# A change to a kernel

A Trainium2 kernel in raw Bass. Each change is traced through the code before it is run; then its result is given, and at the end why.

## The inputs

From the reference program:

~~~python
kernel_name = 'mk_flamingo_gated_d4_seqx_r8_2cd954'
~~~

The reference program's inputs, by name, type and shape:

~~~text
x: float32 [32, 64, 256]
ctx_2048: float32 [32, 64, 256]
mask_BxS2_bk0: bool [32, 64]
g_xattn: float32 [4]
g_ffn: float32 [4]
L0_ffn_gate_w: float32 [8, 256]
L0_ffn_w1: float32 [8, 256, 176]
L0_ffn_w3: float32 [8, 256, 176]
L0_ffn_w2: float32 [8, 176, 256]
L0_ffn_sw1: float32 [256, 352]
L0_ffn_sw3: float32 [256, 352]
L0_ffn_sw2: float32 [352, 256]
L1_xattn_Wq: float32 [256, 256]
L1_xattn_Wg: float32 [256, 256]
L1_xattn_bg: float32 [256]
L1_xattn_Wkv: float32 [512, 256]
L1_xattn_Wo: float32 [256, 256]
L1_ffn_router_w: float32 [8, 256]
L1_ffn_gate_w: float32 [8, 512, 256]
L1_ffn_up_w: float32 [8, 512, 256]
L1_ffn_down_w: float32 [8, 256, 512]
L2_xattn_Wq: float32 [256, 256]
L2_xattn_Wk: float32 [64, 256]
L2_xattn_Wv: float32 [64, 256]
L2_xattn_Wfc: float32 [256, 256]
L2_xattn_bfc: float32 [256]
L2_ffn_W1: float32 [7, 256, 256]
L2_ffn_Wg: float32 [7, 256, 256]
L2_ffn_W2: float32 [7, 256, 256]
L2_ffn_Ws1: float32 [256, 256]
L2_ffn_Wsg: float32 [256, 256]
L2_ffn_Ws2: float32 [256, 256]
L2_ffn_gate_w: float32 [256, 7]
L2_ffn_gate_b: float32 [7]
L2_ffn_biases: float32 [7]
L3_xattn_decay: float32 []
L3_xattn_W_in: float32 [256, 256]
L3_xattn_b_in: float32 [256]
L3_xattn_W_out: float32 [256, 256]
L3_xattn_b_out: float32 [256]
L3_xattn_gamma: float32 [256]
L3_xattn_beta: float32 [256]
L3_ffn_w1: float32 [1024, 256]
L3_ffn_w2: float32 [256, 1024]
~~~

## The kernel

This version passes the check below. Parts that the changes do not touch are left out, as marked.

~~~python
from contextlib import ExitStack
import numpy as np
import concourse.bass as bass
from concourse import mybir
ACT = mybir.ActivationFunctionType
ALU = mybir.AluOpType
AX = mybir.AxisListType
F32 = mybir.dt.float32
F32R = mybir.dt.float32r
BF16 = mybir.dt.bfloat16
F16 = mybir.dt.float16
I32 = mybir.dt.int32
# ... lines 13 to 16 left out
D = 256
DC = D // P
BATCH, SEQ = 32, 64
TOK = BATCH * SEQ
TILES = TOK // P
BT = 4
# ... lines 23 to 40 left out
def build_program(nc, io):
    ctx = ExitStack()
    with ctx:
# ... lines 44 to 49 left out
        X = sb("resid", [P, TILES, D])
        ident = sb("ident", [P, P])
# ... lines 52 to 61 left out
        ln_rstd = sb("ln_rstd", [P, TILES])
# ... lines 63 to 80 left out
        bank = [ctx.enter_context(nc.psum_tensor(f"bank{i}", [P, 512], F32)) for i in range(8)]
# ... lines 82 to 109 left out
        class Phase:
# ... lines 111 to 115 left out
            def of(self, names):
                assert len(names.split()) <= len(self.all)
                return self.all[:len(names.split())]
        early, late = Phase("early", 27), Phase("late", 32)
# ... lines 120 to 141 left out
        const_set, gates_set, ident_set = sem("const_set"), sem("gates_set"), sem("ident_set")
# ... lines 143 to 171 left out
        def make_norm(sublayer, parts=None, split=None, turn=0):
# ... lines 173 to 204 left out
            def vector_rest(dve, i, at=0):
                for c in range(DC):
                    dve.wait_ge(n.hi, (n.first_tp + i) * DC + c + 1)
                    dve.tensor_tensor(flat(xlo[:, c:c + 1, ds(i * BLK, BLK)]), bank[at + c][:, :],
                                      flat(xhi[:, c:c + 1, ds(i * BLK, BLK)]).bitcast(F32),
                                      ALU.subtract).then_inc(n.lo, 1)
# ... lines 211 to 229 left out
        scan.loaded, scan.masks, scan.keep, scan.chain = sems("scan", "loaded masks keep chain")
        scan.strip = sb("scan_strip", [P, 2 * BATCH - 2])
        scan.totals = sb("scan_totals", [1, BATCH])
        def make_scan():
# ... lines 234 to 240 left out
            def gpsimd(pool):
                pool.memset(of_row, 0.0).then_inc(scan.masks, 1)
                for h in range(2):
                    pool.wait_ge(scan.masks, 1 + h)
                    pool.affine_select(out=of_row, in_=of_row, compare_op=ALU.not_equal, fill=1.0,
                                       base=1 - SEQ * (h + 1), pattern=[[1, SEQ]], channel_multiplier=1).then_inc(scan.masks, 1)
# ... lines 247 to 250 left out
            def vector_powers(dve):
                dve.wait_ge(scan.keep, 1)
                dve.wait_ge(scan.masks, 3)
# ... lines 254 to 278 left out
        RING = 4
# ... lines 280 to 287 left out
        def layer0_attention(before, done):
# ... lines 289 to 294 left out
            low_max, bias, total, inv, scale = lay(RING), lay(2), lay(RING), lay(2), lay(2)
# ... lines 296 to 312 left out
            def gpsimd(pool):
# ... lines 314 to 322 left out
                for i in range(BLOCKS):
                    pool.wait_ge(norm.stat, (i + 1) * 2 * BT)
# ... lines 325 to 330 left out
            def scalar(act):
                scalar_in(act, 0, 0)
                def step(t, k):
                    j = k % 2
                    if inside(t - 2):
# ... lines 336 to 338 left out
                        act.activation(probT[:, j, :], TURN[j][:, 0:P], ACT.Copy, scale=gates[:, 0:1]).then_inc(s.probT, 1)
# ... lines 340 to 354 left out
            def vector(dve):
                def stats(i):
# ... lines 357 to 359 left out
                    for k in range(BT):
                        t = i * BT + k
                        dve.wait_ge(norm.stat, i * 2 * BT + BT)
                        dve.bn_aggr(ln_mv[:, t, :], ln_stat[:, t, :]).then_inc(norm.stat, 1)
                def masks():
# ... lines 365 to 373 left out
                def step(t, k):
# ... lines 375 to 378 left out
                    if inside(t):
# ... lines 380 to 382 left out
                        dve.tensor_reduce(low_max[:, k:k + 1], SCORE[j][:, 0:P], AX.X, ALU.max, negate=True).then_inc(s.soft, 1)
# ... lines 384 to 386 left out
                    if inside(t):
                        dve.wait_ge(s.soft, t * SOFT + 1)
                        dve.tensor_scalar(bias[:, j:j + 1], low_max[:, k:k + 1], D ** -0.5, None, ALU.mult).then_inc(s.soft, 1)
                    if inside(t - 2):
                        dve.wait_ge(s.sums, t * 2 - 3)
                        dve.scalar_tensor_tensor(scale[:, j:j + 1], low_max[:, k2:k2 + 1], BARRED / 16, inv[:, j:j + 1], ALU.is_lt, ALU.mult).then_inc(s.sums, 1)
                        dve.wait_ge(s.out, t - 1)
                        dve.wait_ge(s.sums, t * 2 - 2)
                        dve.scalar_tensor_tensor(x_tile(t - 2), OUT[j][:, 0:D], scale[:, j:j + 1], x_tile(t - 2), ALU.mult, ALU.add).then_inc(done, 1)
# ... lines 396 to 409 left out
            def tensor(pe):
                tensor_in(pe, 0, 0)
                def step(t, k):
# ... lines 413 to 425 left out
                    if inside(t - 1):
                        hold(pe, s.exp, t)
                        pe.transpose(TURN[1 - j][:, 0:P], prob[:, 1 - j, :], ident[:, :]).then_inc(s.probT_ps, 1)
# ... lines 429 to 438 left out
        def make_router(name, use, lay, experts, w_rows, dram_w, dram_b=None, dram_bias=None):
# ... lines 440 to 469 left out
            def vector_weights(dve):
# ... lines 471 to 481 left out
                dve.tensor_tensor(w_lo[:, :, 0:E], src, w_hi[:, :, 0:E].bitcast(F32), ALU.subtract).then_inc(r.w, 1)
# ... lines 483 to 514 left out
        gated_sems = sems("gated", "raw raw_late zeroed shared hi lo hi0 lo0 kept0 kept1 shift mask ranks chain which")
# ... lines 516 to 518 left out
        def make_ternary():
# ... lines 520 to 567 left out
            def vector(dve, i, op):
# ... lines 569 to 573 left out
                else:
                    dve.wait_ge(below_there, 6 * i + 2 * m + h + 1)
                    dve.scalar_tensor_tensor(to, src, above[:, m, n:n + 1], to, ALU.is_gt, ALU.subtract).then_inc(tern, 1)
# ... lines 577 to 628 left out
        IN_RING, OUT_RING, AHEAD_IN = 7, 4, 4
# ... lines 630 to 646 left out
        def make_sorter(E, K, NT, EACH, use, gate, router, small, lay, p, rows, columns, biased, everywhere=False):
# ... lines 648 to 680 left out
            def vector_choose(dve, between=lambda x: None):
                link = links[0]
                dve.wait_ge(router.kept, router.all_kept)
                if biased:
                    link(dve.tensor_tensor(logits, logits, router.bias_in[:, 0:1, :].to_broadcast([P, TILES, E]), ALU.add))
                    link(dve.tensor_reduce(best, logits, AX.X, ALU.max))
                    dve.tensor_tensor(logits, logits, over_experts(best), ALU.subtract).then_inc(router.soft, 1)
# ... lines 688 to 708 left out
                if not biased:
                    dve.tensor_tensor(ex[:, 1:K, :], peak[:, 1:K, :], peak[:, 0:1, :].to_broadcast([P, K - 1, TILES]), ALU.subtract).then_inc(router.soft, 1)
# ... lines 711 to 756 left out
            def vector_slots(dve):
# ... lines 758 to 769 left out
                dve.tensor_tensor(o.token, slot, pad, ALU.subtract).then_inc(p.slots, 1)
# ... lines 771 to 852 left out
        def sorted_experts(name, sublayer, split, turn, gate, before, done, g, experts, top, inner, shared_inner, router_args, at,
# ... lines 854 to 930 left out
            shift = lay(TILES)
# ... lines 932 to 936 left out
            def scalar_norm(act, i):
                act.wait_ge(p.shift, i + 1)
                if i >= 2:
                    act.wait_ge(p.kept[i % 2], 16 * (i // 2))
                for k in range(BT):
                    t = i * BT + k
                    act.activation(through[i % 2][:, k, :], X[:, t, :], ACT.Identity, scale=ln_rstd[:, t:t + 1],
                                   bias=shift[:, t:t + 1]).then_inc(norm.xn, 1)
            def vector_shift(dve, i):
                tiles = slice(i * BT, (i + 1) * BT)
                dve.wait_ge(norm.rstd, sublayer * TILES + (i + 1) * BT)
                dve.scalar_tensor_tensor(shift[:, tiles], ln_mv[:, tiles, 0], -1.0, ln_rstd[:, tiles], ALU.mult, ALU.mult).then_inc(p.shift, 1)
# ... lines 949 to 1019 left out
            def gpsimd(pool):
                pool.wait_ge(*before)
                pool.sem_clear(early.range)
                router.gpsimd(pool)
                for i in range(BLOCKS):
                    pool.wait_ge(norm.stat, sublayer * 2 * TILES + (i + 1) * 2 * BT)
# ... lines 1026 to 1035 left out
                pool.tensor_tensor(slo[:, :], raw_s, shi[:, :].bitcast(F32), ALU.subtract).then_inc(p.lo0, 1)
                for n in range(STAGES):
                    e = ORDER[n]
                    pool.wait_ge(p.hi, HIGH_PARTS * (n + 1))
                    for h in range(LOW_PARTS):
                        here = slice(e * EACH + h * EACH // LOW_PARTS, e * EACH + (h + 1) * EACH // LOW_PARTS)
                        pool.tensor_tensor(rlo[:, here], staging[:, n % STAGES, h * EACH // LOW_PARTS:(h + 1) * EACH // LOW_PARTS],
                                           rhi[:, here].bitcast(F32), ALU.subtract).then_inc(p.lo, 1)
# ... lines 1044 to 1063 left out
                for j in range(NT):
                    pool.wait_ge(s.lo, j + 1)
                    if j == 0:
                        pool.sem_clear(late.range)
# ... lines 1068 to 1073 left out
            def scalar(act):
                act.wait_ge(*before)
# ... lines 1076 to 1101 left out
                for j in range(NT + 2):
# ... lines 1103 to 1115 left out
                    if j >= 2:
# ... lines 1117 to 1120 left out
                        act.activation(y_out[:, i % OUT_RING, :], bank[6 + i % 2][:, 0:D], ACT.Copy,
                                       scale=got[:, i % IN_RING, D + 1:D + 2]).then_inc(s.out, 1)
# ... lines 1123 to 1132 left out
            def vector_choose(dve):
# ... lines 1134 to 1151 left out
                dve.tensor_tensor(ex[:, 1:K, :], peak[:, 1:K, :], peak[:, 0:1, :].to_broadcast([P, K - 1, TILES]), ALU.subtract).then_inc(router.soft, 1)
# ... lines 1153 to 1187 left out
            def vector_low_weights(dve, n):
                here = slice(ORDER[n] * EACH, (ORDER[n] + 1) * EACH)
                dve.wait_ge(p.hi, HIGH_PARTS * (n + 1))
                dve.tensor_tensor(rlo[:, here], staging[:, n % STAGES, :], rhi[:, here].bitcast(F32), ALU.subtract).then_inc(p.lo_late, 1)
            def vector_low(dve, j):
                dve.wait_ge(s.hi, j + 1)
                dve.tensor_copy(dest[:, j:j + 1], got[:, j % IN_RING, D:D + 1])
                dve.tensor_tensor(xT_lo[:, j % 2].rearrange("p c n -> p (c n)"), bank[j % 2][:, 0:DC * P],
                                  xT_hi[:, j % 2].rearrange("p c n -> p (c n)").bitcast(F32), ALU.subtract).then_inc(s.lo, 1)
            def vector(dve):
                dve.wait_ge(*before)
                for i in range(BLOCKS):
                    for t in range(i * BT, (i + 1) * BT):
                        next_stat(dve, t)
                    dve.wait_ge(norm.stat, sublayer * 2 * TILES + i * 2 * BT + BT)
                    for t in range(i * BT, (i + 1) * BT):
                        dve.bn_aggr(ln_mv[:, t, :], ln_stat[:, t, :]).then_inc(norm.stat, 1)
# ... lines 1205 to 1213 left out
                for u in range(UNITS):
# ... lines 1215 to 1220 left out
                    dve.tensor_tensor(whole_lo[0:m, u % 2, :], act_s[0:m, u % 2, :], whole_hi[0:m, u % 2, :].bitcast(F32),
                                      ALU.subtract).then_inc(p.alo, 1)
# ... lines 1223 to 1231 left out
                for j in range(NT + 1):
# ... lines 1233 to 1237 left out
                    if j >= 1:
# ... lines 1239 to 1241 left out
                        dve.tensor_tensor(aT_lo[0:KR, i % 2].rearrange("p c n -> p (c n)"), bank[4 + i % 2][0:KR, 0:DC * P],
                                          aT_hi[0:KR, i % 2].rearrange("p c n -> p (c n)").bitcast(F32), ALU.subtract).then_inc(s.alo, 1)
# ... lines 1244 to 1246 left out
                for c in range(TILES // 2 + 1):
                    if c < TILES // 2:
                        dve.wait_ge(s.pair, c + 1)
                        dve.tensor_tensor(flat(X[:, 2 * c:2 * c + 2, :]), flat(X[:, 2 * c:2 * c + 2, :]), two(c, 0), ALU.add).then_inc(s.acc, 1)
# ... lines 1251 to 1254 left out
                dve.sem_inc(done, TILES)
# ... lines 1256 to 1303 left out
            def tensor(pe):
                pe.wait_ge(*before)
# ... lines 1306 to 1417 left out
        def layer1_attention(before, done):
# ... lines 1419 to 1421 left out
            AUG = P + HC
# ... lines 1423 to 1428 left out
            summary = lay(2, 2, DC, AUG)
            gate, scaled = lay(2, D), lay(2, D)
# ... lines 1431 to 1469 left out
            def gpsimd(pool):
# ... lines 1471 to 1480 left out
                pool.wait_ge(*before)
# ... lines 1482 to 1486 left out
            def scalar(act):
# ... lines 1488 to 1493 left out
                def step(t, k):
# ... lines 1495 to 1503 left out
                    if inside(t):
                        act.wait_ge(s.keyq_ps, t + 1)
                        act.activation(neg[:, j, :], KEYQ[:, :], ACT.Relu, scale=-1.0).then_inc(s.neg, 1)
                        act.wait_ge(s.neg, t + 1)
                        act.activation(grown[:, j, :], neg[:, j, :], ACT.Exp, scale=-1.0).then_inc(s.grown, 1)
                        act.wait_ge(s.val_ps, t + 1)
                        act.activation(values[:, j, :, 0:P], VAL[:, 0:D].rearrange("p (c e) -> p c e", c=DC), ACT.Copy).then_inc(s.values, 1)
                        act.activation(gate[:, j, :], VAL[:, D:2 * D], ACT.Tanh, scale=0.5).then_inc(s.gate, 1)
# ... lines 1512 to 1514 left out
            def vector_bias(dve):
# ... lines 1516 to 1526 left out
                dve.scalar_tensor_tensor(bias_parts, bias_part[:, 2, :], ident[0:3, 2:3], bias_parts, ALU.mult, ALU.add).then_inc(s.parts, 1)
            def vector(dve):
                dve.wait_ge(*before)
# ... lines 1530 to 1535 left out
                def step(t, k):
# ... lines 1537 to 1550 left out
                    if inside(t - 2):
                        dve.wait_ge(s.out, t - 1)
                        dve.scalar_tensor_tensor(x_tile(t - 2), OUT[:, D:2 * D], gates[:, 1:2], x_tile(t - 2), ALU.mult, ALU.add).then_inc(done, 1)
# ... lines 1554 to 1583 left out
            def tensor(pe):
# ... lines 1585 to 1592 left out
                pe.wait_ge(*before)
# ... lines 1594 to 1653 left out
        quant_sems = sems("quant", "chain scale shifted tp turned")
        def make_quant(use, lay, scratch, dst):
            n = Names()
            n.chain, n.scale, n.shifted, n.tp, n.turned = quant_sems
# ... lines 1658 to 1661 left out
            def vector(dve, norm, i, tiles):
# ... lines 1663 to 1665 left out
                dve.tensor_reduce(peak, tiles[:, :, :], AX.X, ALU.max, apply_absolute_value=True).then_inc(n.chain, 1)
# ... lines 1667 to 1669 left out
                dve.reciprocal(rate[:, block], n.step[:, block]).then_inc(n.scale, 1)
                dve.wait_ge(n.scale, g + 1)
# ... lines 1672 to 1684 left out
            def scalar(act, i):
                act.wait_ge(n.tp, n.first + i + 1)
                for c in range(DC):
                    act.activation(dst[:, c, i * BLK:(i + 1) * BLK], bank[6 + c][:, :], ACT.Copy, bias=-MAGIC).then_inc(n.turned, 1)
# ... lines 1689 to 1693 left out
        def layer1_experts(before, done):
# ... lines 1695 to 1753 left out
            shift, peak_x, step, rate_x, square = lay(TILES), lay(BT), lay(TILES), lay(TILES), lay(BT)
# ... lines 1755 to 1780 left out
            def gpsimd(pool):
                pool.wait_ge(*before)
                pool.sem_clear(late.range)
# ... lines 1784 to 1803 left out
            def scalar_norm(act, i):
                act.wait_ge(p.shift, i + 1)
# ... lines 1806 to 1808 left out
                for k in range(BT):
                    t = i * BT + k
                    act.activation(through[i % 2][:, k, :], X[:, t, :], ACT.Identity, scale=ln_rstd[:, t:t + 1],
                                   bias=shift[:, t:t + 1]).then_inc(norm.xn, 1)
# ... lines 1813 to 1831 left out
            def scalar_shift(act, j):
# ... lines 1833 to 1835 left out
                act.activation(shifted[:, j % 2, :], prod[:, j % 4, :], ACT.Copy, scale=rate[:, j:j + 1], bias=MAGIC).then_inc(s.shifted, 1)
            def scalar_back(act, j):
# ... lines 1838 to 1840 left out
                act.activation(wholeT[:, j % 2, :], bank[5 + j % 2][:, :], ACT.Copy, bias=-MAGIC).then_inc(s.wholeT, 1)
            def scalar_out(act, j):
# ... lines 1843 to 1846 left out
                act.activation(y_out[:, j % OUT_RING, :], bank[7][:, 0:D], ACT.Copy, scale=out_scale[:, j:j + 1]).then_inc(s.out, 1)
            def scalar(act):
                act.wait_ge(*before)
# ... lines 1850 to 1877 left out
            def vector_shift(dve, i):
                tiles = slice(i * BT, (i + 1) * BT)
                dve.wait_ge(norm.rstd, 3 * TILES + (i + 1) * BT)
                dve.scalar_tensor_tensor(shift[:, tiles], ln_mv[:, tiles, 0], -1.0, ln_rstd[:, tiles], ALU.mult, ALU.mult).then_inc(p.shift, 1)
# ... lines 1882 to 1885 left out
            def vector_rows(dve, i):
# ... lines 1887 to 1901 left out
                dve.tensor_scalar(row_out[:, i % 2, :, 0:D // 2].bitcast(BF16), rounded[:, i % 2, :, :], MAGIC, None, ALU.subtract).then_inc(p.rowed, 1)
# ... lines 1903 to 1921 left out
            def vector_tile(dve, link, j):
# ... lines 1923 to 1934 left out
                dve.tensor_reduce(peak[:, j:j + 1], prod[:, j % 4, :], AX.X, ALU.max, apply_absolute_value=True).then_inc(s.peak, 1)
# ... lines 1936 to 1941 left out
            def vector(dve):
                dve.wait_ge(*before)
# ... lines 1944 to 1966 left out
                dve.sem_inc(done, TILES)
# ... lines 1968 to 2013 left out
            def tensor(pe):
                pe.wait_ge(*before)
# ... lines 2016 to 2051 left out
        def layer2_attention(before, done):
# ... lines 2053 to 2062 left out
            AUG = 16
# ... lines 2064 to 2075 left out
            bias = lay(D)
# ... lines 2077 to 2123 left out
            def early_vector(dve):
# ... lines 2125 to 2130 left out
                dve.tensor_scalar(bias, raw_b, gates[:, 2:3], None, ALU.mult).then_inc(s.bias, 1)
# ... lines 2132 to 2140 left out
            def gpsimd(pool):
# ... lines 2142 to 2152 left out
                def biased(h):
                    for e in range(PT):
                        t = h * PT + e
                        pool.wait_ge(norm.xn, norm.first * BT + t + 1)
                        pool.tensor_tensor(x_tile(t), x_tile(t), bias, ALU.add).then_inc(s.biased, 1)
# ... lines 2158 to 2166 left out
                pool.wait_ge(*before)
                pool.sem_clear(early.range)
                norm.gpsimd_stats(pool)
                pool.wait_ge(s.bias, 1)
# ... lines 2171 to 2197 left out
            def scalar(act):
# ... lines 2199 to 2218 left out
                def step(i, x):
                    if inside(i, x, UNITS):
                        act.wait_ge(s.shifted, i * ROUND + x + 1)
                        act.activation(prob[:, x % 2, :], score[:, x % 2, :], ACT.Exp, scale=HD ** -0.5).then_inc(s.exp, 1)
# ... lines 2223 to 2246 left out
            def tensor_summary(pe):
# ... lines 2248 to 2256 left out
                for j, w in enumerate((raw_in, raw_out)):
                    for c in range(DC):
                        for a in range(DC):
                            tp = pe.transpose(bank[j][:, c * D + a * P:c * D + (a + 1) * P], w[:, a, c * P:(c + 1) * P], ident[:, :])
                tp.then_inc(weight.turned, 1)
                pe.wait_ge(m.kept, 1)
                for c in range(DC):
                    tp = pe.transpose(bank[6][:, D + c * BATCH:D + (c + 1) * BATCH], pooled_rows[:, c * P:(c + 1) * P], ident[0:BATCH, 0:BATCH])
# ... lines 2265 to 2280 left out
            def vector(dve):
                dve.wait_ge(*before)
# ... lines 2283 to 2286 left out
                def step(i, x):
# ... lines 2288 to 2290 left out
                    if inside(i, x, UNITS):
# ... lines 2292 to 2294 left out
                        dve.tensor_reduce(top[:, x % 2, :], got, AX.X, ALU.max).then_inc(s.top, 1)
# ... lines 2296 to 2298 left out
                        dve.tensor_tensor(score[:, x % 2, :].rearrange("p (g k) -> p g k", g=GROUPS), got,
                                          top[:, x % 2, :].unsqueeze(2).to_broadcast([P, GROUPS, SEQ]), ALU.subtract).then_inc(s.shifted, 1)
# ... lines 2301 to 2308 left out
                    if x % 4 == 2 and inside(i, x - 10, UNITS):
# ... lines 2310 to 2312 left out
                        dve.scalar_tensor_tensor(x_tile(t), OUT[:, 2 * P:2 * P + D], gates[:, 2:3], x_tile(t), ALU.mult, ALU.add).then_inc(done, 1)
                        hold(dve, done, before[1] + t + 1)
                        next_stat(dve, t)
                over_units(dve, step, 10)
            def tensor_context(pe, h, at):
# ... lines 2318 to 2322 left out
                for c in range(DC):
                    for e in range(PT):
                        tp = pe.transpose(IN[:, (c * PT + e) * P:(c * PT + e + 1) * P], ctx_in[:, at * PT + e, c * P:(c + 1) * P], ident[:, :])
                tp.then_inc(s.ctx_ps, 1)
            def tensor_tokens(pe, h, at):
# ... lines 2328 to 2333 left out
                for c in range(DC):
                    for e in range(PT):
                        tp = pe.transpose(IN[:, (c * PT + e) * P:(c * PT + e + 1) * P], xn[:, at * PT + e, c * P:(c + 1) * P], ident[:, :])
# ... lines 2337 to 2371 left out
            def tensor(pe):
                pe.wait_ge(s.fold, 2 * DC)
                for c in range(DC):
                    for a in range(DC):
                        pe.transpose(bank[0][:, c * D + a * P:c * D + (a + 1) * P], raw_q[:, a, c * P:(c + 1) * P], ident[:, :])
                for m in range(2):
                    for a in range(DC):
                        pe.transpose(bank[1][:, m * D + a * P:m * D + (a + 1) * P], fold_f[:, a, m, :], ident[:, :])
                for j, w in enumerate((raw_k, raw_v)):
                    for c in range(DC):
                        at = (j * DC + c) * GD
                        tp = pe.transpose(bank[2][:, at:at + GD], w[0:GD, c * P:(c + 1) * P], ident[0:GD, 0:GD])
# ... lines 2384 to 2392 left out
                def step(i, x):
                    if inside(i, x - 1, UNITS):
# ... lines 2395 to 2399 left out
                        for c in range(SC):
                            mm = pe.matmul(READ[c * 2 * AUG:(c + 1) * 2 * AUG, pair * P:(pair + 1) * P], vblk[:, slot, c, :],
                                           probT[:, (x - 1) % 2, c * P:(c + 1) * P], start=True, stop=True, skip_group_check=True)
                        if pair == PAIRS - 1:
                            mm.then_inc(s.readT_ps, 1)
                    if inside(i, x, UNITS):
                        hold(pe, s.exp, i * ROUND + x + 1)
                        for c in range(SC):
                            tp = pe.transpose(TURN[:, c * P:(c + 1) * P], prob[:, x % 2, c * P:(c + 1) * P], ident[:, :])
# ... lines 2409 to 2411 left out
                    if x % 4 == 1 and inside(i, x - 5, UNITS):
                        t = nth(i, x - 5, TILE_U)
                        hold(pe, s.readT, 2 * nth(i, x - 5, TILE_U) + 2)
                        if not isinstance(t, int) or t:
                            hold(pe, done, before[1] + t)
                        for j in range(2):
                            for m in range(PAIRS):
                                at = (j * PAIRS + m) * P
                                tp = pe.transpose(OUT[:, at:at + P], readT[:, j, m * P:(m + 1) * P], ident[:, :])
                        tp.then_inc(s.read, 1)
                    if x % 4 == 3 and inside(i, x - 7, UNITS):
                        hold(pe, s.att, nth(i, x - 7, TILE_U) + 1)
                        for j in range(2):
                            tp = pe.transpose(OUT[:, j * P:(j + 1) * P], attended[:, j], ident[:, :])
# ... lines 2426 to 2435 left out
        def layer2_experts(before, done):
# ... lines 2437 to 2449 left out
            (
                p.raw, p.raw_late, _, p.shared, p.hi, p.lo, p.hi0, p.lo0, p.kept0, p.kept1, p.shift,
# ... lines 2452 to 2458 left out
            ) = early.of("up1 up2 silu hid ahi alo down hot "
# ... lines 2460 to 2499 left out
            shift = lay(TILES)
# ... lines 2501 to 2517 left out
            def gpsimd_weights(pool, e):
# ... lines 2519 to 2525 left out
                for h in range(PIECES):
                    here, there = slice(e * EACH + h * PIECE, e * EACH + (h + 1) * PIECE), slice(h * PIECE, (h + 1) * PIECE)
                    pool.wait_ge(p.hi, e * PIECES + h + 1)
                    pool.tensor_tensor(rlo[:, here], staging[:, e % STAGES, there], rhi[:, here].bitcast(F32), ALU.subtract).then_inc(p.lo, 1)
# ... lines 2530 to 2536 left out
            def sync(sp):
                router.sync(sp)
                sp.wait_ge(*before)
# ... lines 2540 to 2547 left out
            def gpsimd(pool):
                pool.wait_ge(*before)
                pool.sem_clear(late.range)
# ... lines 2551 to 2553 left out
                pool.tensor_tensor(slo[:, :], raw_s[:, :], shi[:, :].bitcast(F32), ALU.subtract).then_inc(p.lo0, 1)
                def low(u):
                    pool.wait_ge(p.ahi, u + 1)
                    pool.tensor_tensor(whole_lo[:, u % 2, :], act_s[:, u % 2, :], whole_hi[:, u % 2, :].bitcast(F32),
                                       ALU.subtract).then_inc(p.alo, 1)
# ... lines 2559 to 2578 left out
            def scalar_norm(act, i):
                act.wait_ge(p.shift, i + 1)
                if i >= 2:
                    act.wait_ge(p.kept[i % 2], 16)
                for k in range(BT):
                    t = i * BT + k
                    act.activation(through[i % 2][:, k, :], X[:, t, :], ACT.Identity, scale=ln_rstd[:, t:t + 1],
                                   bias=shift[:, t:t + 1]).then_inc(norm.xn, 1)
# ... lines 2587 to 2591 left out
            def scalar(act):
                act.wait_ge(*before)
# ... lines 2594 to 2642 left out
            def vector_low(dve, j):
                dve.wait_ge(s.hi, j + 1)
                dve.tensor_tensor(xT_lo[:, j % 2].rearrange("p c n -> p (c n)"), bank[j % 2][:, 0:DC * P],
                                  xT_hi[:, j % 2].rearrange("p c n -> p (c n)").bitcast(F32), ALU.subtract).then_inc(s.lo, 1)
# ... lines 2647 to 2652 left out
            def vector_shared(dve, b):
                dve.wait_ge(p.down, (b + 1) * IC)
                for k in range(BT):
                    t = b * BT + k
                    dve.scalar_tensor_tensor(X[:, t, :], bank[4 + k // 2][:, k % 2 * D:k % 2 * D + D], GATE, X[:, t, :],
                                             ALU.mult, ALU.add).then_inc(p.acc, 1)
            def vector(dve):
                dve.wait_ge(*before)
                norm.vector_means(dve)
                for i in range(BLOCKS):
                    dve.wait_ge(norm.rstd, norm.all_there - TILES + (i + 1) * BT)
                    tiles = slice(i * BT, (i + 1) * BT)
                    dve.scalar_tensor_tensor(shift[:, tiles], ln_mv[:, tiles, 0], -1.0, ln_rstd[:, tiles], ALU.mult, ALU.mult).then_inc(p.shift, 1)
# ... lines 2666 to 2691 left out
                for j in range(NT + 1):
# ... lines 2693 to 2697 left out
                    if j >= 1:
                        i = j - 1
                        dve.wait_ge(s.ahi, i + 1)
                        dve.tensor_tensor(aT_lo[:, i % 2].rearrange("p c n -> p (c n)"), bank[4 + i % 2][:, 0:IC * P],
                                          aT_hi[:, i % 2].rearrange("p c n -> p (c n)").bitcast(F32), ALU.subtract).then_inc(s.alo, 1)
# ... lines 2703 to 2707 left out
                dve.sem_inc(done, TILES)
# ... lines 2709 to 2720 left out
            def tensor_down(pe, u):
                b, q = divmod(u, IC)
                hold(pe, p.alo, u + 1)
                for k in range(BT):
# ... lines 2725 to 2727 left out
                    for a, w in ((whole_hi, shi), (whole_hi, slo), (whole_lo, shi)):
                        mm = pe.matmul(bank[4 + k // 2][:, k % 2 * D:k % 2 * D + D], a[:, u % 2, k * P:(k + 1) * P], down_w(w, q),
                                       start=q == 0 and k % 2 == 0 and n == 0, stop=q == IC - 1 and n == 2, skip_group_check=True)
                        n += 1
                mm.then_inc(p.down, 1)
            def tensor_in(pe, j):
# ... lines 2734 to 2736 left out
                for c in range(DC):
                    tp = pe.transpose(bank[j % 2][:, c * P:(c + 1) * P], got[:, j % GATHERS, c * P:(c + 1) * P], ident[:, :])
                tp.then_inc(s.in_ps, 1)
            def tensor(pe):
                pe.wait_ge(*before)
# ... lines 2742 to 2770 left out
                for j in range(NT + 2):
# ... lines 2772 to 2784 left out
                    if 1 <= j <= NT:
# ... lines 2786 to 2789 left out
                        for c in range(IC):
                            tp = pe.transpose(bank[4 + i % 2][:, c * P:(c + 1) * P], act32[:, i % 2, c * P:(c + 1) * P], ident[:, :])
# ... lines 2792 to 2807 left out
        def make_whole_weights():
# ... lines 2809 to 2845 left out
            def vector_means(dve):
# ... lines 2847 to 2849 left out
                link(dve.tensor_reduce(w.mean, all_sums.rearrange("p (q m) -> p m q", m=2), AX.X, ALU.add))
# ... lines 2851 to 2853 left out
            def vector_op(m, op):
                def step(dve):
# ... lines 2856 to 2858 left out
                    elif op == 1:
                        link(dve.tensor_scalar(tern[:, m, :], v, MAGIC, -1.0, ALU.subtract, ALU.max))
# ... lines 2861 to 2863 left out
            w.vector_steps = [vector_means] + [vector_op(m, op) for m in range(2) for op in range(3)]
            def tensor_turn(pe):
                for q in range(4):
                    m, half = divmod(q, 2)
                    pe.wait_ge(whole.tern, was.tern + m + 1)
                    for j in range(IC):
                        at = j * D + half * P if m == UP else (j % 2) * I + (half * IC // 2 + j // 2) * P
                        tp = pe.transpose(bank[q][:, :].bitcast(BF16)[:, j * P:(j + 1) * P], tern[:, m, at:at + P], identb[:, :])
                    tp.then_inc(whole.w_tp, 1)
            def scalar_keep(act):
                for q in range(4):
                    act.wait_ge(whole.w_tp, was.w_tp + q + 1)
                    to = w.up[:, q, :] if q < 2 else flat(w.down[:, q % 2 * IC // 2:(q % 2 + 1) * IC // 2, :])
                    act.activation(to, bank[q][:, :].bitcast(BF16), ACT.Copy).then_inc(whole.w, 1)
            w.sync, w.scalar_size, w.sync_sizes, w.tensor_turn, w.scalar_keep = sync, scalar_size, sync_sizes, tensor_turn, scalar_keep
            return w
        whole_weights = Names()
        def layer3_attention(before, done):
            whole_weights.made = make_whole_weights()
            whole = whole_weights.made
            lay = Layout()
            lay.at = whole.small
            summary = router_rows["f0"][0:BATCH, :]
            stat, mean_var, var_eps, rstd, shift = lay(TILES, 6), lay(TILES, 2), lay(TILES), lay(TILES), lay(TILES)
# ... lines 2888 to 2901 stand in the diff
                sp.dma_start(affine[:, 0, :], io["L3_xattn_gamma"].partition_broadcast(P)).then_inc(weight.loaded, 16)
                sp.dma_start(affine[:, 1, :], io["L3_xattn_beta"].partition_broadcast(P)).then_inc(weight.loaded, 16)
            def vector_affine(dve):
                dve.wait_ge(weight.loaded, was.loaded + 16 * 2)
                dve.tensor_scalar(gain, affine[:, 0, :], gates[:, 3:4], None, ALU.mult).then_inc(s.affine, 1)
                dve.tensor_scalar(offset, affine[:, 1, :], gates[:, 3:4], None, ALU.mult).then_inc(s.affine, 1)
            layer3_lead.sync, layer3_lead.sync_sizes, layer3_lead.scalar_size = lead_sync, whole.sync_sizes, whole.scalar_size
            layer3_lead.vector_steps = whole.vector_steps + [vector_affine]
            def sync(sp):
                pass
            def gpsimd(pool):
                pool.memset(spread, 0.0).then_inc(s.masks, 1)
                pool.wait_ge(s.masks, 1)
                at = spread.rearrange("r k (h t) -> r k h t", h=2)
                pool.affine_select(out=at, in_=at, compare_op=ALU.not_equal, fill=1.0, base=0,
                                   pattern=[[2, TILES], [1, 2], [0, SEQ]], channel_multiplier=-1).then_inc(s.masks, 1)
                pool.wait_ge(*before)
                norm.gpsimd_stats(pool)
                pool.wait_ge(s.affine, 2)
                def block(i):
                    hold(pool, s.normed, i * BT + BT)
                    tiles = X[:, ds(i * BT, BT), :]
                    pool.tensor_tensor(tiles, tiles, offset.unsqueeze(1).to_broadcast([P, BT, D]), ALU.add).then_inc(s.offset, 1)
                    hold(pool, s.stat, i * 2 * BT + 2 * BT)
                    at = ds(i * BT, BT)
                    pool.tensor_scalar(var_eps[:, at], mean_var[:, at, 1], LN_EPS, 1.0, ALU.add, ALU.mult).then_inc(s.rstd, 1)
                    hold(pool, s.rstd, i * 2 + 1)
                    pool.tensor_tensor(rstd[:, at], var_eps[:, at], neg_half[:, 0:BT], ALU.pow).then_inc(s.rstd, 1)
                for i in range(BLOCKS):
                    block(i)
            def scalar(act):
# ... lines 2933 to 2939 stand in the diff
            def vector(dve):
                dve.wait_ge(*before)
                norm.vector_means(dve)
                def shifts(i):
                    tiles = slice(i * BT, (i + 1) * BT)
                    dve.wait_ge(norm.rstd, norm.all_there - TILES + (i + 1) * BT)
                    dve.scalar_tensor_tensor(shift[:, tiles], ln_mv[:, tiles, 0], -1.0, ln_rstd[:, tiles], ALU.mult, ALU.mult).then_inc(s.affine, 1)
                def sums(i):
# ... lines 2948 to 2959 stand in the diff
                        dve.bn_aggr(mean_var[:, t, :], stat[:, t, :]).then_inc(s.stat, 1)
                def outputs(i):
                    dve.wait_ge(s.rstd, i * 2 + 2)
                    dve.wait_ge(s.offset, i + 1)
# ... lines 2964 to 2974 stand in the diff
                    for k in range(BT):
                        dve.wait_ge(norm.stat, 7 * 2 * TILES + i * 2 * BT + k + 1)
                        dve.bn_aggr(ln_mv[:, i * BT + k, :], ln_stat[:, i * BT + k, :]).then_inc(norm.stat, 1)
                shifts(0)
                shifts(1)
                for i in range(BLOCKS + 1):
                    if i < BLOCKS:
                        sums(i)
                    if i + 2 < BLOCKS:
                        shifts(i + 2)
                    if i:
                        outputs(i - 1)
            def tensor(pe):
# ... lines 2988 to 3000 stand in the diff
            I = 1024
            IC = I // P
            HALF = I // 2
            UP = 0
            weights = whole_weights.made
            up_w, down_w, out_factor = weights.up, weights.down, weights.out_factor
            lay = Layout()
            lay.at = weights.free
            norm = make_norm(7)
            gelu_scale, shift = lay(TILES), lay(TILES)
            hidden, shifted, wholeT = lay(2, I), lay(2, I), lay(2, I, dt=BF16)
            xqT = lay(DC, TOK, dt=BF16)
            quant = make_quant(0, lay, flat(shifted), xqT)
            peak, unit, rate, out_scale = lay(2), lay(2), lay(2), lay(BT)
            s = Names()
            (
                s.raw, s.size, s.total, s.chain, s.ternary, s.tern, s.shifted, s.w_tp, s.w, s.up, s.relu, s.once,
                s.prod, s.peak, s.pair, s.rate, s.turned, s.wholeT, s.down, s.acc
            ) = whole_sems
            was = whole_used
            stored = sem("stored")
            through = (xn, ctx_sb)
            def sync(sp):
                with sp.Fori(0, BLOCKS) as i:
                    sp.wait_ge(s.acc, was.acc + i * BT + BT)
                    sp.dma_start(block_of(io["out"], i), X[:, ds(i * BT, BT), :]).then_inc(stored, 16)
                sp.wait_ge(stored, 16 * BLOCKS)
            def gpsimd(pool):
                for i in range(BLOCKS):
                    pool.wait_ge(norm.stat, 7 * 2 * TILES + (i + 1) * 2 * BT)
                    norm.gpsimd_rstd(pool, i)
            def scalar_norm(act, i):
# ... lines 3033 to 3035 left out
                for k in range(BT):
                    t = i * BT + k
                    act.activation(through[i % 2][:, k, :], X[:, t, :], ACT.Identity, scale=ln_rstd[:, t:t + 1],
                                   bias=shift[:, t:t + 1]).then_inc(norm.xn, 1)
            def vector_offset(dve, i):
                tiles = slice(i * BT, (i + 1) * BT)
                dve.wait_ge(norm.rstd, norm.all_there - TILES + (i + 1) * BT)
                dve.scalar_tensor_tensor(shift[:, tiles], ln_mv[:, tiles, 0], -1.0, ln_rstd[:, tiles], ALU.mult, ALU.mult).then_inc(s.chain, 1)
            def scalar_gelu(act, T, k):
                act.wait_ge(s.up, was.up + T + 1)
                act.wait_ge(s.shifted, was.shifted + T - 1)
                for h in range(2):
                    act.activation(hidden[:, k % 2, h * HALF:(h + 1) * HALF], bank[2 * (k % 2) + h][:, :], ACT.Gelu,
                                   scale=gelu_scale[:, ds(T, 1)]).then_inc(s.relu, 1)
            def scalar_back(act, T, k):
                act.wait_ge(s.turned, was.turned + T + 1)
                for h in range(2):
                    act.activation(wholeT[:, k % 2, h * HALF:(h + 1) * HALF], bank[4 + h][:, :], ACT.Copy, bias=-MAGIC).then_inc(s.wholeT, 1)
            def vector_peak(dve, T, k):
                j = slice(k % 2, k % 2 + 1)
                dve.wait_ge(s.relu, was.relu + T * 2 + 2)
                dve.tensor_reduce(peak[:, j], hidden[:, k % 2, :], AX.X, ALU.max, apply_absolute_value=True).then_inc(s.peak, 1)
# ... lines 3058 to 3079 left out
            def tensor_turn(pe, T, k):
                hold(pe, s.shifted, was.shifted + T + 1)
                for c in range(IC):
                    tp = pe.transpose(bank[4 + c // 4][:, c % 4 * P:(c % 4 + 1) * P], shifted[:, k % 2, c * P:(c + 1) * P], ident[:, :])
# ... lines 3084 to 3096 left out
            def scalar(act):
# ... lines 3098 to 3107 left out
                def step(i, more):
                    for k in range(BT):
                        T = i * BT + k
# ... lines 3111 to 3114 left out
            def vector(dve):
                dve.wait_ge(*before)
# ... lines 3117 to 3125 left out
                def step(i, more):
                    for k in range(BT):
                        T = i * BT + k
# ... lines 3129 to 3138 left out
                dve.sem_inc(done, TILES)
            def tensor(pe):
# ... lines 3141 to 3147 left out
                def step(i, more):
                    for k in range(BT):
                        T = i * BT + k
# ... lines 3151 to 3158 left out
        done = sem("done")
        makers = [layer0_attention, layer0_experts, layer1_attention, layer1_experts,
                  layer2_attention, layer2_experts, layer3_attention, layer3_experts]
        sublayers = [make((done, j * TILES), done) for j, make in enumerate(makers)]
# ... lines 3163 to 3217 left out
~~~

## The check

Each version is built for the chip and then run in the instruction-level simulator with its race detector on. The run must end, and the outputs must be finite and agree with the reference within bounds. A version can fail by a data race, a semaphore race, a deadlock, NaN or inf, wrong values, a read of memory that it has not written, or a refusal by the build. The simulator fills memory that was never written with NaN and refuses most reads of bytes that still belong to an earlier tile.

## Change 1, to the kernel above

~~~diff
--- before.py
+++ after.py
@@ -2888,14 +2888,16 @@
             affine, gain, offset = lay(2, D), lay(D), lay(D)
             assert lay.at <= whole.free, lay.at
             lay.at = whole.free
-            y = lay(TILES, D)
-            scaled = lay(2, BT, D)
+            normed = lay(TILES, D)
             spread = lay(TILES, P)[0:BATCH]
+            SUMS = 8
             norm = make_norm(6)
+            def y(t):
+                return bank[4 + t % SUMS // 2][:, t % 2 * D:t % 2 * D + D]
             s = Names()
             (
-                s.masks, s.spread, s.normed, s.y, s.stat, s.rstd, s.affine, s.offset, s.scaled
-            ) = late.of("masks spread normed y stat rstd affine offset scaled")
+                s.masks, s.spread, s.normed, s.stat, s.rstd, s.affine, s.offset, s.scaled
+            ) = late.of("masks spread normed stat rstd affine offset scaled")
             was = count_weights(loaded=16 * 2, turned=0, ready=0)
             def lead_sync(sp):
                 whole.sync(sp)
@@ -2933,7 +2935,7 @@
                 def norm_block(i):
                     act.wait_ge(s.affine, 3 + i)
                     for t in range(i * BT, (i + 1) * BT):
-                        act.activation(y[:, t, :], X[:, t, :], ACT.Identity, scale=ln_rstd[:, t:t + 1], bias=shift[:, t:t + 1]).then_inc(s.normed, 1)
+                        act.activation(normed[:, t, :], X[:, t, :], ACT.Identity, scale=ln_rstd[:, t:t + 1], bias=shift[:, t:t + 1]).then_inc(s.normed, 1)
                 for i in range(BLOCKS):
                     norm_block(i)
                 whole.scalar_keep(act)
@@ -2948,12 +2950,7 @@
                     for k in range(BT):
                         t = i * BT + k
                         dve.wait_ge(s.spread, t // 2 + 1)
-                        dve.wait_ge(s.normed, t + 1)
-                        dve.tensor_tensor(y[:, t, :], y[:, t, :], bank[6 + k // 2][:, k % 2 * D:k % 2 * D + D], ALU.add).then_inc(s.y, 1)
-                    for k in range(BT):
-                        t = i * BT + k
-                        dve.wait_ge(s.y, t + 1)
-                        dve.bn_stats(stat[:, t, :], y[:, t, :]).then_inc(s.stat, 1)
+                        dve.bn_stats(stat[:, t, :], y(t)).then_inc(s.stat, 1)
                     for k in range(BT):
                         t = i * BT + k
                         dve.wait_ge(s.stat, i * 2 * BT + k + 1)
@@ -2964,11 +2961,11 @@
                     dve.wait_ge(s.affine, 2)
                     for k in range(BT):
                         t = i * BT + k
-                        dve.scalar_tensor_tensor(scaled[:, i % 2, k, :], y[:, t, :], mean_var[:, t, 0:1], gain, ALU.subtract, ALU.mult).then_inc(s.scaled, 1)
+                        dve.scalar_tensor_tensor(y(t), y(t), mean_var[:, t, 0:1], gain, ALU.subtract, ALU.mult).then_inc(s.scaled, 1)
                     for k in range(BT):
                         t = i * BT + k
                         dve.wait_ge(s.scaled, t + 1)
-                        dve.scalar_tensor_tensor(X[:, t, :], scaled[:, i % 2, k, :], rstd[:, t:t + 1], X[:, t, :], ALU.mult, ALU.add).then_inc(done, 1)
+                        dve.scalar_tensor_tensor(X[:, t, :], y(t), rstd[:, t:t + 1], X[:, t, :], ALU.mult, ALU.add).then_inc(done, 1)
                     for k in range(BT):
                         dve.wait_ge(done, before[1] + i * BT + k + 1)
                         next_stat(dve, i * BT + k)
@@ -2988,13 +2985,14 @@
                 pe.wait_ge(*before)
                 pe.wait_ge(s.masks, 2)
                 for t in range(TILES):
-                    k = t % BT
-                    if t >= BT and k % 2 == 0:
-                        pe.wait_ge(s.y, t - BT + 2)
-                    mm = pe.matmul(bank[6 + k // 2][:, k % 2 * D:k % 2 * D + D], spread[:, t, :], summary, start=True, stop=True)
-                    if k % 2:
+                    if t >= SUMS and t % 2 == 0:
+                        pe.wait_ge(done, before[1] + t - SUMS + 2)
+                    pe.wait_ge(s.normed, t + 1)
+                    pe.matmul(y(t), ident[:, :], normed[:, t, :], start=True, stop=False, skip_group_check=True)
+                    mm = pe.matmul(y(t), spread[:, t, :], summary, start=False, stop=True, skip_group_check=True)
+                    if t % 2:
                         mm.then_inc(s.spread, 1)
-                    if t == BT - 1:
+                    if t == SUMS - 1:
                         whole.tensor_turn(pe)
             return sync, gpsimd, scalar, vector, tensor
         def layer3_experts(before, done):
~~~

### Trace

1. The diff, hunk by hunk.
   - Layout: `y` (16 x 256 fp32) becomes `normed` at the same place and size. `scaled` (8 KiB per partition) goes, so `spread` starts 8 KiB lower. `y(t)` is now PSUM, banks 4 to 7. The `y` semaphore leaves `late.of`.
   - ACT writes `normed[:, t, :]`.
   - DVE `sums`: the add and its waits on `s.normed` and `s.y` go, and `bn_stats` reads `y(t)`.
   - DVE `outputs`: the first scalar_tensor_tensor works in place on `y(t)`, and the second reads it.
   - PE: two matmuls per tile, waits on `done` and `s.normed`, and `tensor_turn` at t=7 instead of t=3.

2. Index arithmetic. `4 + t % SUMS // 2` gives bank 4 for t=0,1, bank 5 for 2,3, bank 6 for 4,5, bank 7 for 6,7, and bank 4 again for 8,9. t=15 gives bank 7, columns 256:512. Each fp32 output is 1 KiB and two fill a 2 KiB bank. No output crosses a bank.

3. Does the second `start=True` in a bank spoil the first tile? At t=0 `ident` x `normed` overwrites columns 0:256, then `start=False` adds `spread` x `summary`. At t=1 `start=True` clears bits over the whole bank. The Trainium skill's PSUM page says that only bits are cleared, not data. Tile 0's group is already finished, and tile 1's own columns get their bits set before its second matmul. No group is open when the other starts. The sum is kept.

4. Operands. `ident[:, :]` and `normed[:, t, :]` are fp32 with K=128, M=128, N=256. `spread[:, t, :]` and `summary` have K=32, M=128, N=256. Both write partitions 0 to 127. The identity passes `normed` through, so the sum equals the old add apart from fp32 rounding. The two DVE operations each have one PSUM tensor input, with `gain` or `X` in SBUF and a pointer scalar in SBUF; the in-place PSUM write is fp32. All are legal.

5. Who writes `normed` before PE reads it? ACT's activation does `.then_inc(s.normed, 1)`, and PE has `pe.wait_ge(s.normed, t + 1)`: 1 at t=0, 9 at t=8, 16 at t=15. ACT counts in tile order. `normed` has a slot per tile and is never reused here, so no write-after-read arises.

6. Can DVE read a bank while PE still writes it? `s.spread` rises on the last matmul of each odd t. DVE waits `t // 2 + 1`: tile 0 needs 1, which comes after both tiles of bank 4; tile 6 needs 4; tile 15 needs 8. The increment sits on the matmul itself, and matmuls complete in program order, so both halves of the bank are quiet.

7. Can PE return to a bank too early? At t=8 it waits `done` >= before+2, tiles 0 and 1 finished; t=10 needs +4, t=12 +6, t=14 +8. `done` rises on the second scalar_tensor_tensor, the last reader of `y(t)`. Odd t follows its even neighbour. Both columns of the bank are released together, so no PE write meets a DVE access of that bank.

8. Deadlock? DVE order: shifts 0 and 1, sums 0, shifts 2, sums 1, shifts 3, outputs 0, sums 2, outputs 1, sums 3, outputs 2, outputs 3. Sums 0 and 1 need t=0 to 7, which have no `done` wait, and affine counts 3 and 4, which shifts 0 and 1 supply. Sums 2 needs t=8 to 11, hence done +4 from outputs 0, which is earlier. Sums 3 needs +8 from outputs 1, also earlier. Pool's `block(0)` needs `s.normed` 4 and `s.stat` 8, from ACT and sums 0. No cycle closes.

9. `tensor_turn` at t=7 waits `whole.tern`, whose producers are in `whole.vector_steps`, handed to `layer3_lead`. It writes banks 0 to 3, disjoint from 4 to 7. ACT runs `scalar_keep` after all norm blocks, and no norm block waits on the turn. Delaying the turn blocks nothing.

10. DVE dependencies on itself. `bn_stats` reads `y(t)`; the in-place write comes after `s.rstd` i*2+2, which Pool raises only after `s.stat` (i+1)*8. That also covers `mean_var`. The second operation waits `s.scaled` t+1: 1, 2 and so on to 16. The removed `s.normed` wait in `sums` is covered through PE's wait and `s.spread`.

11. Banks 4 and 5 are new here. Does a neighbouring sublayer use them at that moment? PE has `pe.wait_ge(*before)`, and the previous experts raise `done` by TILES at DVE's end. Afterwards, `vector_offset` for sublayer 7 follows DVE's `wait_ge(*before)`, and the ACT norm uses `shift`. Thus the chain to writes of banks 4 to 7 begins after the last `done` of this sublayer. Part of the PE and ACT start is left out.

12. Semaphore positions shift by one in `late`. Nine names become eight, all within the range cleared by `pool.sem_clear(late.range)`. No printed line addresses one by number.

13. `spread` moves from free+24 KiB to free+16 KiB, and Pool's memset stands before Pool's `wait_ge(*before)`. Could layer2_experts still use those bytes? The region lies above `whole.free`, past the whole-weight buffers that are filled while layer2_experts runs. The layout of layer2_experts against it is left out, so the lines shown prove neither overlap nor separation. Space only shrinks.

14. Weighing. The riskiest new access is PE's overwrite of bank 4 at t=8 against DVE's in-place work; `pe.wait_ge(done, before[1] + t - SUMS + 2)` closes it. No fault follows from the printed code. The remaining doubt is the early memset at the moved `spread`, which could surface as a data race. The forecast is a pass.

Verdict before the run: it passes the check (chance of passing: 75 in 100).

### Result

The version passed the check. It also gave the right result on a Trainium2 chip.

## Why change 1 passed

A near version failed with a data race:

~~~text
PsumBankConflict: PSUM bank conflict (core 0): DVE READ(bank4) and the earlier PE WRITE(bank4) both use PSUM bank 4, partitions 0-31, and nothing orders them: the earlier instruction is PE instruction #4583 and engine DVE is only synchronized with PE instructions through #4582.
Prior Instruction I-22376 :  PE Matmult wait:S[late_2]>=2 out=[dt.float32@bank4_set+256:[[512, 128], [1, 256]]] in=[dt.float32@work_set+7956:[[19600, 128], [1, 256]], dt.float32@ident_set:[[128, 128], [1, 128]]] start_tensor_calc=True stop_tensor_calc=False tile_size=(128, 128) tile_position=(0, 0) 
[cut]
~~~

From that version to this one:

~~~diff
--- before.py
+++ after.py
@@ -2950,5 +2950,5 @@
                     for k in range(BT):
                         t = i * BT + k
-                        dve.wait_ge(s.spread, t + 1)
+                        dve.wait_ge(s.spread, t // 2 + 1)
                         dve.bn_stats(stat[:, t, :], y(t)).then_inc(s.stat, 1)
                     for k in range(BT):
@@ -2986,9 +2986,11 @@
                 pe.wait_ge(s.masks, 2)
                 for t in range(TILES):
-                    if t >= SUMS:
-                        pe.wait_ge(done, before[1] + t - SUMS + 1)
+                    if t >= SUMS and t % 2 == 0:
+                        pe.wait_ge(done, before[1] + t - SUMS + 2)
                     pe.wait_ge(s.normed, t + 1)
                     pe.matmul(y(t), ident[:, :], normed[:, t, :], start=True, stop=False, skip_group_check=True)
-                    pe.matmul(y(t), spread[:, t, :], summary, start=False, stop=True, skip_group_check=True).then_inc(s.spread, 1)
+                    mm = pe.matmul(y(t), spread[:, t, :], summary, start=False, stop=True, skip_group_check=True)
+                    if t % 2:
+                        mm.then_inc(s.spread, 1)
                     if t == SUMS - 1:
                         whole.tensor_turn(pe)
~~~

The place most likely to break is sharing: `y(t)` puts tiles t and t+1 in one PSUM bank, PE writes there while DVE reads. The trn2 PSUM page decides it: two engines may not use one bank and quadrant at once, even at disjoint columns.

Here `if t % 2: mm.then_inc(s.spread, 1)` counts full banks, and `dve.wait_ge(s.spread, t // 2 + 1)` makes `bn_stats` on tile 0 wait for tile 1's last matmul. On reuse, `pe.wait_ge(done, before[1] + t - SUMS + 2)` at t=8 needs both tiles 0 and 1 finished before bank 4 is overwritten.

The near version counted single tiles. Its message shows the PE matmul `wait:S[late_2]>=2` with output `bank4_set+256`: the wait `s.normed` >= 2 and those columns are t=1, the identity matmul. DVE was synchronized only through #4582, while that matmul is #4583. Its DVE read is likely `bn_stats` of `y(0)`; the message does not print that instruction. The same version's reuse wait at t=8 asked only `done` +1, leaving DVE free to read tile 1 in bank 4; no message shows that pair.

The has_written bits also hold: tile 1's `start=True` comes after tile 0's group is complete, and clears bits, not data.

The trace in hindsight. The forecast was right. Steps 6 and 7 decided it: they checked both directions of the bank sharing, fill before read and last read before refill, by bank and not by tile. Recounted: `t // 2 + 1` is 1, 4 and 8 for tiles 0, 6 and 15, and the reuse waits are +2, +4, +6 and +8 at t=8, 10, 12 and 14.

Step 9 leaned on the left-out lines that run `whole.vector_steps`, step 11 on the left-out starts of PE and ACT in layer3_experts, and step 13 on the unprinted layout of layer2_experts. The pass shows that the simulator met no race at the moved `spread`; for the chip it shows one correct result, not an order.

To carry over. When a change moves a tile into PSUM with two tiles to a bank and two engines on it, check that both the fill count and the release wait cover the whole bank, not the one tile.
